# A change to a kernel

A Trainium2 kernel in raw Bass. Each change is traced through the code before it is run; then its result is given, and at the end why.

## The inputs

From the reference program:

~~~python
kernel_name = 'mk_lm_tower_d1_tok_ids1024_r4_fee1c9'
_drawn_inputs = setup_inputs
def setup_inputs(seed: int=0):
    np.random.seed(seed)
    _w = jnp.asarray
    def _rec_inputs():
        import jax
        import jax.numpy as jnp
        _rk = jax.random.key(seed)
        x = jax.random.randint(jax.random.fold_in(_rk, 1), (8, 256), 0, 31993, jnp.int32)
        return x
    x = _rec_inputs()
    def _L0_tok_setup():
        import jax, jax.numpy as jnp
        import numpy as np
        VOCAB_SIZE = 8000
        EMBED_DIM = 256
        def _trunc_normal(key, shape, lo=-3.0, hi=3.0):
            return jax.random.truncated_normal(key, lo, hi, shape, dtype=jnp.float32)
        key = jax.random.key(seed)
        k_x, k_w = jax.random.split(key)
        x = jax.random.randint(k_x, (4, 512), 0, VOCAB_SIZE, dtype=jnp.int64 if jax.config.read('jax_enable_x64') else jnp.int32)
        embeddings = _trunc_normal(k_w, (VOCAB_SIZE, EMBED_DIM))
        return {'x': x, 'embeddings': embeddings}
    _L0_tok_all = _L0_tok_setup()
    _L0_tok_in = {k: v for k, v in _L0_tok_all.items() if k in ('embeddings',)}
    del _L0_tok_all
    def _L0_attn_setup():
        import jax, jax.numpy as jnp
        import numpy as np
        N_HEADS = 16
        def _rotate_half(t):
            shp = t.shape
            t2 = t.reshape(*shp[:-1], shp[-1] // 2, 2)
            return jnp.stack((-t2[..., 1], t2[..., 0]), axis=-1).reshape(shp)
        key = jax.random.key(seed)
        k1, k2, k3 = jax.random.split(key, 3)
        B, N, D = (2, 512, 256)
        x = jax.random.normal(k1, (B, N, D), dtype=jnp.float32)
        w_qkv = jax.random.normal(k2, (D, 3 * D), dtype=jnp.float32) * D ** (-0.5)
        w_proj = jax.random.normal(k3, (D, D), dtype=jnp.float32) * D ** (-0.5)
        return {'x': x, 'w_qkv': w_qkv, 'w_proj': w_proj}
    _L0_attn_all = _L0_attn_setup()
    _L0_attn_in = {k: v for k, v in _L0_attn_all.items() if k in ('w_qkv', 'w_proj')}
    del _L0_attn_all
    def _L0_ffn_setup():
        import jax, jax.numpy as jnp
        import numpy as np
        B, S, H, E = (2, 2048, 256, 8)
        SCALE = 0.5
        key = jax.random.key(seed)
        k1, k2 = jax.random.split(key)
        x = jax.random.normal(k1, (B, S, H), dtype=jnp.float32)
        gate_w = jax.random.normal(k2, (E, H), dtype=jnp.float32) * 0.02
        coeff = SCALE * (1.0 + 0.05 * jnp.arange(E, dtype=jnp.float32))
        expert_w = coeff[:, None, None] * jnp.eye(H, dtype=jnp.float32)
        return {'x': x, 'gate_w': gate_w, 'expert_w': expert_w}
    _L0_ffn_all = _L0_ffn_setup()
    _L0_ffn_in = {k: v for k, v in _L0_ffn_all.items() if k in ('gate_w', 'expert_w')}
    del _L0_ffn_all
    return {'x': x, 'L0_tok_embeddings': _L0_tok_in['embeddings'], 'L0_attn_w_qkv': _L0_attn_in['w_qkv'], 'L0_attn_w_proj': _L0_attn_in['w_proj'], 'L0_ffn_gate_w': _L0_ffn_in['gate_w'], 'L0_ffn_expert_w': _L0_ffn_in['expert_w']}
def setup_inputs(seed=0):
    import zlib
    import numpy as np
    out = dict(_drawn_inputs(seed))
    spreads = {}
    factors = {}
    for name, (base, spread) in spreads.items():
        noise = np.random.default_rng([zlib.crc32(name.encode()), seed]).standard_normal(out[name].shape)
        drawn = base * np.exp(spread * noise) if base else spread * noise
        out[name] = jnp.asarray(drawn.astype(out[name].dtype))
    for name, factor in factors.items():
        out[name] = (out[name] * factor).astype(out[name].dtype)
    return out
~~~

## The kernel

This version passes the check below. Parts that the changes do not touch are left out, as marked.

~~~python
from contextlib import ExitStack
import numpy as np
import concourse.bass as bass
from concourse import mybir
F32 = mybir.dt.float32
F32R = mybir.dt.float32r
I32 = mybir.dt.int32
U32 = mybir.dt.uint32
ALU = mybir.AluOpType
ACT = mybir.ActivationFunctionType
AX = mybir.AxisListType
P = 128
# ... lines 13 to 15 left out
N_EXP = 8
STACKS = 3
VALS = 3
ROUTED = 6
BLOCKS = ROUTED * 2 + N_EXP - 1
PAIRS = (BLOCKS + 1) // 2
REGION = (ROUTED * 2 + 1) * P
NOWHERE = 1 << 30
def rope_tables(n, hd):
# ... lines 25 to 29 left out
    both = np.stack([cos, sin], axis=1).astype(np.float32)
    return np.ascontiguousarray(both.reshape(n // P, P, 2, hd).transpose(1, 0, 2, 3))
def position_tables(n_rows):
# ... lines 33 to 35 left out
    flat = [e, e * REGION - 1, np.arange(ROUTED * 2) * P, (e[None, :] <= e[:, None]).reshape(-1), j,
            (j[:, None] * P + e[None, :] * REGION).reshape(-1), e * n_rows]
    flat = np.concatenate(flat)[None, :].repeat(P, 0)
    return np.ascontiguousarray(np.concatenate([flat, p + 1, p + P * np.arange(ROUTED * 2)[None, :]], 1).astype(np.float32))
def tower(nc, x, emb, w_qkv, w_proj, gate_w, expert_w, rope, ramp, out):
    NB, N, _ = out.shape
    V, D = emb.shape
    HD = rope.shape[3]
    NH = D // HD
    NT = N // P
    C = D // P
    GROUPS = NH // 4
    SCALE = float(HD) ** -0.5
    KS = 3 * HD
    KM = KS + 2
    assert NT == 2 and C == 2 and NH == 16 and HD == 16 and NB % 2 == 0
    with ExitStack() as ctx:
# ... lines 53 to 56 left out
        def sem(name):
            return ctx.enter_context(nc.semaphore(name))
        rope_sb = sb("rope_sb", [P, NT, 2, HD])
        tables = sb("tables", [P, ramp.shape[1]])
        at = np.cumsum([0, N_EXP, N_EXP, ROUTED * NT, N_EXP * N_EXP, BLOCKS, BLOCKS * N_EXP, N_EXP, 1, ROUTED * NT])
        ramp_sb, tab_start, tab_full, tab_lower, tab_block, tab_row, tab_column, tab_next, tab_ids = [
            tables[:, int(a):int(z)] for a, z in zip(at, at[1:])]
# ... lines 64 to 76 left out
        ids = sb("ids", [P, NB * NT], I32)
        h0 = sb("h0", [P, NB * NT, D])
# ... lines 79 to 85 left out
        ROW = 2 * D + 4
        with ExitStack() as late:
            def over(name, shape, dt=F32):
                return late.enter_context(nc.sbuf_tensor(name, shape, dt))
            blank = over("blank", [P, ROW])
            blank_at = over("blank_at", [P, N_EXP], U32)
            n_rows = over("n_rows", [P, N_EXP])
            fuller = over("fuller", [P, N_EXP, ROUTED * NT])
# ... lines 94 to 107 left out
            block_column = over("block_column", [P, BLOCKS], I32)
            result = [over(f"result{i}", [P, 2, D]) for i in range(2)]
            res = over("res", [P, NT, D])
        rope_a = sb("rope_a", [P, NT, 2 * NH, HD])
        rope_b = sb("rope_b", [P, NT, 2 * NH, HD])
        qk = sb("qk", [P, NT, 4, HD, 8])
        parts = sb("parts", [P, 2, 4, N], F32R)
        Q_LOW, Q_HIGH, K_HIGH, K_LOW = range(4)
        with nc.sbuf_tensor("ew_raw", [P, C, N_EXP * D], F32) as ew_raw:
            pass
        late_stacks = sb("late_stacks", [P, 8, 2, N], F32R)
        stacks = [sb(f"stacks{i}", [P, 8, 2, N], F32R) for i in range(2)] + [late_stacks]
        vals = [sb(f"vals{i}", [P, NT, NH, STRIP]) for i in range(VALS)]
        block_high = [stacks[0][:, 2 * i, :, :].rearrange("p j n -> p (j n)") for i in range(2)]
        block_low = [stacks[0][:, 2 * i + 1, :, :].rearrange("p j n -> p (j n)") for i in range(2)]
        neg_max = sb("neg_max", [P, 2, NT, 8])
# ... lines 124 to 130 left out
        o_rs = sb("o_rs", [P, NT, NH])
        o_n = sb("o_n", [P, NT, NH, HD])
# ... lines 133 to 145 left out
        ends = [tab_start] + [sb(f"ends{b}", [P, N_EXP])[:, :] for b in range(ROUTED)]
        row_no = sb("row_no", [P, NT])
        row_at = sb("row_at", [P, ROUTED, NT], U32)
# ... lines 149 to 156 left out
        wide_raw = ew_raw[:, :, :].rearrange("p c n -> p (c n)")
        fetched = [[wide_raw[:, (2 * i + j) * ROW:(2 * i + j + 1) * ROW] for j in range(2)] for i in range(3)]
        sorted_rows = nc.dram_tensor("sorted_rows", [N_EXP * REGION, ROW], F32, kind="Internal").ap()
# ... lines 160 to 169 left out
        ids_in, rope_in, wp_in, ew_in, gw_in = map(sem, "ids_in rope_in wp_in ew_in gw_in".split())
        wqkv_in = [sem(f"wqkv_in{c}") for c in range(C)]
        gathered = [sem(f"gathered{b}") for b in range(NB)]
        h_zero, filled, pool_filled, ident_ok, identr_ok = map(sem, "h_zero filled pool_filled ident_ok identr_ok".split())
        wqkv_h_ok, wqkv_l_ok, wp_h_ok, wp_l_ok = map(sem, "wqkv_h_ok wqkv_l_ok wp_h_ok wp_l_ok".split())
        ew_h_ok, ew_l_ok, gw_h_ok, gw_l_ok = map(sem, "ew_h_ok ew_l_ok gw_h_ok gw_l_ok".split())
        f_stats, f_moments, f_var, f_rstd, f_normed = map(sem, "f_stats f_moments f_var f_rstd f_normed".split())
        xt_ps, xh_ok, xl_ok, v_ps, v_ok, qk_ps = map(sem, "xt_ps xh_ok xl_ok v_ps v_ok qk_ps".split())
        roped, rotated, qkt_ps, qkh_ok, qkl_ok, ones_ok = map(
            sem, "roped rotated qkt_ps qkh_ok qkl_ok ones_ok".split())
        ones_in = sem("ones_in")
        stack_in = sem("stack_in")
        s_ps, max_ok, mh_ok, ml_ok, mt_ps, mt_ok = map(sem, "s_ps max_ok mh_ok ml_ok mt_ps mt_ok".split())
        m_in = [sem("m_in0"), sem("m_in1")]
        t_ps, exp_ok, o_ps, o_ok = map(sem, "t_ps exp_ok o_ps o_ok".split())
        ot_ps, ors_ok, on_ok, ont_ps, oh_ok, ol_ok, proj_ps, h1_ok = map(
            sem, "ot_ps ors_ok on_ok ont_ps oh_ok ol_ok proj_ps h1_ok".split())
        g_stats, g_moments, g_var, g_rstd, g_normed, base_ok = map(
            sem, "g_stats g_moments g_var g_rstd g_normed base_ok".split())
        yt_ps, yh_ok, yl_ok, gate_ps, gate_ok, gatet_ps, score_ok, top_ok, at_ok, mask_ok = map(
            sem, "yt_ps yh_ok yl_ok gate_ps gate_ok gatet_ps score_ok top_ok at_ok mask_ok".split())
        exp_ps, acc_ok, res_ok, out_ok = map(sem, "expert_ps acc_ok res_ok out_ok".split())
# ... lines 192 to 198 stand in the diff
        routed_out = [sem("routed_out0"), sem("routed_out1")]
        SLOTS = 16
        VISITS = 8
        UNITS = 8
        FRONT = dict(stats=-8, norm=-6, x=-5, x_low=-4, qk0=-3, qk1=-1, rotate0=-2, rotate1=0, t0=1, low0=2, t1=3, low1=4, v=5)
        EARLY = dict(stats=-8, norm=-6, x=-5, x_low=-4, qk0=-3, qk1=-2, rotate0=-2, rotate1=-1, t0=0, low0=1, t1=1, low1=2, v=3)
        SECOND = dict(stats=-13, norm=-13, x=-12, x_low=-11, qk0=-10, qk1=-9, rotate0=-9, rotate1=-8, t0=-6, low0=-5, t1=-5,
# ... lines 206 to 211 stand in the diff
            return k < 4
        def front(k, what):
# ... lines 214 to 220 stand in the diff
            return 0 <= b + k < NB
        def steps(step):
            for b in range(-3, NB + 2):
                step(b, b % 2)
        def front_bank(k, t):
            return e_bank if early(k) and t == 1 else f_bank
        def first(b):
            return b == -2
        def second(b):
            return b == -1
        def score_pair(b, v):
            return t_pair if b == 0 and v % 2 else s_pair
        def maxima_slot(b):
            return 9 if b < 3 else 11
        def place(h):
            return 64 * (h % 2), h // 2
        def head(h):
            return 8 * (h % 2) + h // 2
        expert_banks = [e_bank, f_bank] + s_bank
        turn_bank = [f_bank, e_bank]
# ... lines 241 to 249 stand in the diff
        def fetches(m):
            return sum(16 * len(blocks_of(i)) for i in range(m % 3, m + 1, 3))
# ... lines 252 to 261 stand in the diff
            if value > 0:
                engine.wait_ge(semaphore, value)
        block = ctx.enter_context(nc.Block())
        @block.sync
        def _(sp):
            sp.sem_inc(out_ok, 16)
            sp.dma_start(ids[:, :], x).then_inc(ids_in, 16)
            for c in range(C):
                sp.dma_start(wqkv_raw[:, c, :], w_qkv[c * P:(c + 1) * P, :]).then_inc(wqkv_in[c], 16)
            sp.dma_start(rope_sb[:, :, :, :], rope).then_inc(rope_in, 16)
            sp.dma_start(tables[:, :], ramp).then_inc(rope_in, 16)
            sp.dma_start(gw_raw[:, :, :], gate_w).then_inc(gw_in, 16)
# ... lines 274 to 280 stand in the diff
                    r = 64 * half + KS
                    sp.dma_start(stacks[b % STACKS][r:r + 2, 4 * u:4 * u + 4, 0, :].bitcast(F32),
                                 max_rows[8 * half:8 * half + 8, u, :].bitcast(F32)).then_inc(m_in[u], 16)
            def restack(b):
                wait(sp, qkl_ok, b * NT + NT)
# ... lines 286 to 303 stand in the diff
                    sp.wait_ge(routed_out[(m - 3) % 2], sent(m - 3))
                for j in blocks_of(m):
                    row = sp.value_load(block_row[0:1, j:j + 1], min_val=0, max_val=N_EXP * REGION - P)
                    sp.dma_start(fetched[m % 3][j % 2], sorted_rows[bass.ds(row, P), :]).then_inc(block_in[m % 3], 16)
            def store(b):
# ... lines 309 to 319 stand in the diff
                    maximum(b + 1, 0)
# ... lines 321 to 326 stand in the diff
            def ones_rows(i):
# ... lines 328 to 334 stand in the diff
            for m in (PAIRS - 2, PAIRS - 1):
                sp.wait_ge(routed_out[m % 2], sent(m))
        @block.gpsimd
        def _(pool):
            g = nc.gpsimd
            pool.sem_inc(res_ok, 1)
            g.memset(ident[:, :], 0.0).then_inc(pool_filled, 1)
# ... lines 342 to 354 left out
                g.tensor_scalar(row_ids[b % 2], tab_ids[:, b * NT:(b + 1) * NT].rearrange("p (t o) -> p t o", o=1)
                                .broadcast_to([P, NT, ROW - 2 * D]), 0.0, None, ALU.add).then_inc(row_ids_ok, 1)
            def send_rows(b):
                wait(pool, row_at_ok, b + 1)
                wait(pool, row_ids_ok, b + 1)
                wait(pool, base_ok, b + 1)
                for t in range(NT):
# ... lines 362 to 373 stand in the diff
            def send_results(m):
                wait(pool, block_ok, m + 1)
                for j in blocks_of(m):
                    g.indirect_dma_start(out.rearrange("b n d -> (b n) d"),
                                         bass.IndirectOffsetOnAxis(ap=fetched[m % 3][j % 2][:, 2 * D:2 * D + 1].bitcast(U32), axis=0),
                                         result[m % 2][:, j % 2, :], None, bounds_check=NB * N - 1,
                                         oob_is_err=False).then_inc(routed_out[m % 2], 16)
            def gather(b):
                for j in range(b * NT, (b + 1) * NT):
                    pool.wait_ge(h_zero, b + 1)
                    g.indirect_dma_start(h0[:, j, :], None, emb, bass.IndirectOffsetOnAxis(ap=ids[:, j:j + 1], axis=0),
# ... lines 385 to 406 left out
            def finish(b):
                wait(pool, acc_ok, (b - ROUTED) * 16 + 17)
                wait(pool, out_ok, (b - ROUTED) * 16 + 16)
                g.tensor_tensor(res[:, :, :], acc[:, 0, :, :], acc[:, 1, :, :], ALU.add).then_inc(res_ok, 1)
            def expert_weights(ks):
                for k in ks:
                    pool.wait_ge(ew_h_ok, k + 1)
                    w = slice(k % 4 * 2 * D, (k % 4 + 1) * 2 * D)
                    g.tensor_tensor(ew_l[:, k // 4, w], ew_raw[:, k // 4, w], ew_h[:, k // 4, w].bitcast(F32),
                                    ALU.subtract).then_inc(ew_l_ok, 1)
# ... lines 417 to 420 left out
            def step(b, p):
                for s in range(SLOTS):
                    g_at = SLOTS * b + s
# ... lines 424 to 426 left out
                    for k in batches(front, "stats", g_at):
                        f_rs_of(k)
                    for k in batches(post, "stats", g_at):
                        g_rs_of(k)
                    for k in batches(post, "g_norm", g_at):
                        residuals(k)
                    for k in range(ROUTED):
                        if g_at == place_at(k):
                            number_rows(k)
                            send_rows(k)
                            if k == ROUTED - 1:
                                send_blanks()
# ... lines 439 to 445 stand in the diff
                    if s == 6 and b == -2:
                        gather(2)
                        gather(3)
                    if s == 6 and b in (-1, 0):
                        gather(2 * b + 6)
# ... lines 451 to 458 stand in the diff
            gather(1)
            steps(step)
        @block.tensor
        def _(pe):
            mm = nc.tensor.matmul
            tr = nc.tensor.transpose
# ... lines 465 to 496 left out
            def qk_transpose(b, t):
# ... lines 498 to 500 left out
                    wait(pe, roped, b * 2 * NT + 2 * NT)
                else:
                    wait(pe, qkh_ok, b * NT + 1)
                    wait(pe, qkl_ok, b * NT + 1)
                wait(pe, rotated, b * NT + t + 1)
                for i in range(4):
# ... lines 507 to 522 stand in the diff
                wait(pe, ml_ok, b * 2 + u + 1)
                for t in range(NT):
                    m = tr(o_bank[0:16, N + t * P:N + (t + 1) * P].bitcast(F32R),
                           max_parts[:, u, t, :, :, :].rearrange("p i a j -> p (i a j)"), ident_r[:, :])
# ... lines 527 to 538 stand in the diff
            def t_scores_tile(b, v, half, c):
                r, pair = place(2 * v + half)
                m = mm(t_pair[:, half, c * N:(c + 1) * N], stacks[b % STACKS][r:r + KM, pair, 1, c * P:(c + 1) * P],
                       stacks[b % STACKS][r:r + KM, pair, 0, :], start=True, stop=True)
                if c == NT - 1:
                    m.then_inc(t_ps, 1)
            def visit(b, v):
# ... lines 546 to 553 stand in the diff
                        if here(b, 1):
                            scores_tile(b + 1, v, 1 - half, i)
            def outs_free(b, g):
                if g == 0:
                    wait(pe, mt_ok, b * 2 + 2)
                elif here(b, 1):
                    wait(pe, mt_ok, b * 2 + 3)
                else:
                    wait(pe, o_ok, b * GROUPS + g)
            def outputs(b, g):
                wait(pe, exp_ok, b * NH + 4 * g + 4)
# ... lines 565 to 574 left out
            def o_transpose(b, t):
# ... lines 576 to 578 left out
                elif not last(b):
# ... lines 580 to 583 left out
            def on_transpose(b):
                wait(pe, on_ok, b * NT + NT)
                for c in range(C):
                    for t in range(NT):
                        k = (c * NT + t) * P
                        m = tr(m_bank[:, k:k + P],
                               o_n[:, t, c * NH // C:(c + 1) * NH // C, :].rearrange("p h d -> p (h d)"), ident[:, :])
# ... lines 591 to 604 left out
            def gate(b, p):
# ... lines 606 to 618 left out
            def experts(b, p, n):
                banks, k = expert_banks, b - ROUTED
                u, t = n // NT, n % NT
                if k == 0 and n == 0:
                    wait(pe, block_ok, PAIRS)
# ... lines 624 to 628 left out
            def count_places(b):
# ... lines 630 to 632 left out
                    pe.wait_ge(every_ok, 1)
                    wait(pe, qkl_ok, 4 * NT)
                wait(pe, row_at_ok, b)
                wait(pe, mask_ok, b * NT + NT)
                mm(e_bank[:, 0:N_EXP], upper[:, :], mask[:, p, 0, :], start=True, stop=True)
                mm(e_bank[:, N_EXP:2 * N_EXP], upper[:, :], mask[:, p, 1, :], start=True, stop=False)
                mm(e_bank[:, N_EXP:2 * N_EXP], every[:, :], mask[:, p, 0, :], start=False, stop=True)
# ... lines 640 to 646 stand in the diff
                    wait(pe, v_ok, NB)
                if m == 1:
                    wait(pe, row_at_ok, ROUTED)
                for j in blocks_of(m):
                    for c in range(C):
                        k = (j % 2 * C + c) * P
                        i = tr(turn_bank[m % 2][:, k:k + P], fetched[m % 3][j % 2][:, c * P:(c + 1) * P], ident[:, :])
                i.then_inc(bt_ps, 1)
# ... lines 655 to 665 stand in the diff
                                lambda c: ew_h[:, c, bass.ds(w, D)], lambda c: ew_l[:, c, bass.ds(w, D)])
                i.then_inc(block_ps, 1)
            def step(b, p):
                for s in range(SLOTS):
                    g_at = SLOTS * b + s
                    if s % 2 == 0:
                        visit(b, s // 2)
                    if here(b, 0) and s == 3:
                        max_transpose(b, 1)
                    if here(b, 1) and s == maxima_slot(b + 1):
                        max_transpose(b + 1, 0)
                    for k in batches(post, "o1", g_at):
                        if not last(k):
# ... lines 679 to 681 left out
                    for k in batches(post, "proj", g_at):
                        if last(k):
# ... lines 684 to 686 left out
                    for k in batches(post, "gate", g_at):
                        gate(k, k % 2)
                    for k in batches(post, "gate_t", g_at):
# ... lines 690 to 700 left out
                    if here(b, -1) and s == 1:
                        outputs(b - 1, 3)
                    if here(b, 0) and s in (5, 9, 13):
                        outputs(b, (s - 5) // 4)
                    for k in range(ROUTED):
                        if g_at == place_at(k):
                            count_places(k)
# ... lines 708 to 714 stand in the diff
                    for k in batches(post, "o0", g_at):
                        o_transpose(k, 0)
                        if last(k):
                            o_transpose(k, 1)
                    for k in batches(post, "proj", g_at):
                        if not last(k):
                            out_project(k)
# ... lines 722 to 726 left out
        def _(act):
# ... lines 728 to 732 left out
            def values(b):
                wait(act, v_ps, b + 1)
                copy(vals[b % VALS][:, :, :, 0:HD], f_bank[:, :].rearrange("p (t h d) -> p t h d", t=NT, h=NH)).then_inc(v_ok, 1)
# ... lines 736 to 743 left out
            def exp(b, v):
                if v % 2 == 0:
                    wait(act, o_ps, b * GROUPS + v // 2 - 1)
                for half in range(2):
                    wait(act, t_ps, b * NH + 2 * v + half + 1)
                    nc.scalar.activation(probs[:, (2 * v + half) % RING, :, :].rearrange("p c n -> p (c n)"), t_pair[:, half, :],
# ... lines 750 to 761 left out
            def block_top(m):
                n = len(blocks_of(m)) * D
# ... lines 764 to 769 left out
            def expert_weights(k):
                if k == 0:
                    act.wait_ge(ew_in, 16)
                w = slice(k % 4 * 2 * D, (k % 4 + 1) * 2 * D)
                copy(ew_h[:, k // 4, w], ew_raw[:, k // 4, w]).then_inc(ew_h_ok, 1)
            def step(b, p):
                for s in range(SLOTS):
                    g_at = SLOTS * b + s
                    if here(b, 0) and s % 2 == 0:
                        exp(b, s // 2)
                    if here(b, 0) and s == 3:
                        max_row(b, 1)
                    if here(b, -1) and s == 1:
# ... lines 783 to 785 left out
                    if here(b, 0) and s in (6, 10, 14):
# ... lines 787 to 794 left out
                    if here(b, 1) and s == maxima_slot(b + 1):
                        max_row(b + 1, 0)
                    for k in batches(post, "y", g_at):
                        y_high(k, k % 2)
                    for k in batches(post, "gate", g_at):
                        gate_row(k)
# ... lines 801 to 808 stand in the diff
                        act.wait_ge(gw_in, 16)
                        copy(gw_parts[:, :, 0, :], gw_raw[:, :, :]).then_inc(gw_h_ok, 1)
            for c in range(C):
                act.wait_ge(wqkv_in[c], 16)
                copy(wqkv_h[:, c, :], wqkv_raw[:, c, :]).then_inc(wqkv_h_ok, 1)
            act.wait_ge(filled, VALS)
            steps(step)
        @block.vector
        def _(dve):
            v = nc.vector
            def norm_stats(b, src, st, mv, stats, moments):
                for t in range(NT):
                    v.bn_stats(st[:, t, :], src(t)).then_inc(stats, 1)
                for t in range(NT):
                    wait(dve, stats, b * NT + t + 1)
# ... lines 824 to 837 left out
            def rotate(b, t):
# ... lines 839 to 841 left out
                src = front_bank(b, t)[:, :].rearrange("p (h d) -> p h d", d=HD)
                cos = rope_sb[:, t, 0:1, :].broadcast_to([P, 2 * NH, HD])
                v.tensor_tensor(rope_a[:, t, :, :], src, cos, ALU.mult).then_inc(roped, 1)
                swap = front_bank(b, t)[:, :].rearrange("p (h i two) -> p h i two", two=2, i=HD // 2)[:, :, :, ::-1]
                sin = rope_sb[:, t, 1:2, :].broadcast_to([P, 2 * NH, HD]).rearrange("p h (i two) -> p h i two", two=2)
                v.tensor_tensor(rope_b[:, t, :, :].rearrange("p h (i two) -> p h i two", two=2), swap, sin,
                                ALU.mult).then_inc(roped, 1)
            def qk_low(b, t):
                wait(dve, qkh_ok, b * NT + t + 1)
                v.tensor_tensor(parts[:, :, Q_LOW:K_LOW + 1:K_LOW - Q_LOW, t * P:(t + 1) * P].rearrange("p i k n -> p k i n"),
                                front_bank(b, t)[:, :].rearrange("p (k i n) -> p k i n", k=2, i=2),
# ... lines 853 to 865 stand in the diff
                v.tensor_tensor(max_parts[:, u, :, :, 1, :], whole,
                                max_parts[:, u, :, :, 0, :].bitcast(F32), ALU.subtract).then_inc(ml_ok, 1)
            def o_norm(b, t):
                wait(dve, ot_ps, b * NT + t + 1)
                o = strips_bank(b, t)[:, :].rearrange("p (h s) -> p h s", s=STRIP)
                v.reciprocal(o_rs[:, t, :], o[:, :, HD]).then_inc(ors_ok, 1)
                wait(dve, ors_ok, b * NT + t + 1)
                v.tensor_tensor(o_n[:, t, :, :], o[:, :, 0:HD],
                                o_rs[:, t, :].rearrange("p (h o) -> p h o", o=1).broadcast_to([P, NH, HD]),
                                ALU.mult).then_inc(on_ok, 1)
            def o_low(b):
# ... lines 877 to 880 left out
            def residual(b):
# ... lines 882 to 896 left out
            def y_low(b, p):
# ... lines 898 to 901 left out
            def choose(b, p):
                wait(dve, gatet_ps, b + 1)
                both = m_bank[:, N:N + NT * 2 * N_EXP].rearrange("p (t a e) -> p t e a", t=NT, a=2)
                v.tensor_reduce(score[:, :, :], both, AX.X, ALU.add).then_inc(score_ok, 1)
# ... lines 906 to 914 left out
            def find_rows(b):
# ... lines 916 to 926 left out
                v.tensor_reduce(row_no[:, :], placed[:, :, :], AX.X, ALU.add).then_inc(row_no_ok, 1)
                wait(dve, row_no_ok, b + 1)
                v.tensor_copy(row_at[:, b, :], row_no[:, :]).then_inc(row_at_ok, 1)
            def plan_blocks():
# ... lines 931 to 935 left out
                wait(dve, ends_ok, ROUTED)
                v.tensor_scalar(blank_at[:, :], ends[ROUTED], tab_next, None, ALU.add).then_inc(blank_at_ok, 1)
                v.tensor_tensor(n_rows[:, :], ends[ROUTED], tab_start, ALU.subtract).then_inc(plan_ok, 1)
                dve.wait_ge(plan_ok, 1)
                v.tensor_tensor(fuller[:, :, :], per_expert(n_rows[:, :], ROUTED * NT),
                                tab_full.rearrange("p (o k) -> p o k", o=1).broadcast_to([P, N_EXP, ROUTED * NT]),
                                ALU.is_gt).then_inc(plan_ok, 1)
                dve.wait_ge(plan_ok, 2)
                v.tensor_reduce(n_blocks[:, :], fuller[:, :, :], AX.X, ALU.add).then_inc(plan_ok, 1)
                dve.wait_ge(plan_ok, 3)
                v.tensor_tensor(lower[:, :, :], tab_lower.rearrange("p (a e) -> p a e", e=N_EXP),
                                n_blocks[:, :].rearrange("p (o e) -> p o e", o=1).broadcast_to([P, N_EXP, N_EXP]),
                                ALU.mult).then_inc(plan_ok, 1)
                dve.wait_ge(plan_ok, 4)
                v.tensor_reduce(block_end[:, :], lower[:, :, :], AX.X, ALU.add).then_inc(plan_ok, 1)
                dve.wait_ge(plan_ok, 5)
                v.tensor_tensor(block_start[:, :], block_end[:, :], n_blocks[:, :], ALU.subtract).then_inc(plan_ok, 1)
                v.tensor_tensor(ended[:, :, :], per_block(block_end[:, :]), block_no, ALU.is_le).then_inc(plan_ok, 1)
                dve.wait_ge(plan_ok, 6)
                v.tensor_tensor(begun[:, :, :], per_block(block_start[:, :]), block_no, ALU.is_le).then_inc(plan_ok, 1)
                v.tensor_scalar(shift[:, :], block_start[:, :], -float(P), n_rows[:, 0:1], ALU.mult, ALU.subtract).then_inc(plan_ok, 1)
                dve.wait_ge(plan_ok, 8)
                v.tensor_tensor(owner[:, :, :], begun[:, :, :], ended[:, :, :], ALU.subtract).then_inc(plan_ok, 1)
                dve.wait_ge(plan_ok, 9)
                v.tensor_tensor(first_row[:, :, :], tab_row.rearrange("p (j e) -> p j e", e=N_EXP), per_block(shift[:, :]),
                                ALU.add).then_inc(plan_ok, 1)
                dve.wait_ge(plan_ok, 11)
                v.tensor_tensor(owned_row[:, :, :], first_row[:, :, :], owner[:, :, :], ALU.mult).then_inc(plan_ok, 1)
                v.tensor_tensor(owned_column[:, :, :], owner[:, :, :], per_block(tab_column), ALU.mult).then_inc(plan_ok, 1)
                dve.wait_ge(plan_ok, 12)
                v.tensor_reduce(row_sum[:, :], owned_row[:, :, :], AX.X, ALU.add).then_inc(plan_ok, 1)
                dve.wait_ge(plan_ok, 14)
                v.tensor_scalar(block_row[:, :], row_sum[:, :], n_rows[:, 0:1], None, ALU.add).then_inc(plan_ok, 1)
                v.tensor_reduce(column_sum[:, :], owned_column[:, :, :], AX.X, ALU.add).then_inc(plan_ok, 1)
                dve.wait_ge(plan_ok, 16)
                v.tensor_copy(block_column[:, :], column_sum[:, :]).then_inc(plan_ok, 1)
            def block_rest(m):
                n = len(blocks_of(m)) * D
# ... lines 974 to 977 left out
            def block_result(m):
                n = len(blocks_of(m))
# ... lines 980 to 982 left out
                both = wide_raw[:, 2 * (m % 3) * ROW:2 * (m % 3 + 1) * ROW].rearrange("p (j r) -> p j r", j=2)
                v.tensor_tensor(result[m % 2][:, 0:n, :], s_bank[m % 2][:, 0:n * D].rearrange("p (j d) -> p j d", d=D),
                                both[:, 0:n, D:2 * D], ALU.add).then_inc(block_ok, 1)
            def select(b, p, n):
                banks, k = expert_banks, b - ROUTED
# ... lines 988 to 1004 left out
            def weights_low(w_l, raw, w_h, done):
                v.tensor_tensor(w_l, raw, w_h.bitcast(F32), ALU.subtract).then_inc(done, 1)
# ... lines 1007 to 1013 left out
            def step(b, p):
                for s in range(SLOTS):
                    g_at = SLOTS * b + s
                    if here(b, 1) and s % 2:
                        maximum(b + 1, s // 2)
                        if s == 7:
                            max_split(b + 1, 0)
# ... lines 1021 to 1027 stand in the diff
                    if here(b, -2) and not routed(b - 2) and s > 0 and unit_in(b, s - 1) is not None:
                        select(b - 2, p, unit_in(b, s - 1))
                    for k in batches(front, "stats", g_at):
                        f_norm_a(k)
                        if k == 0:
                            qkv_weights_low()
                    for k in batches(front, "norm", g_at):
# ... lines 1035 to 1042 left out
                    for t in range(NT):
                        for k in batches(front, f"low{t}", g_at):
                            qk_low(k, t)
                    for t in range(NT):
                        for k in batches(post, f"norm{t}", g_at):
                            o_norm(k, t)
                    for k in batches(post, "o_low", g_at):
# ... lines 1050 to 1056 stand in the diff
                    for k in batches(post, "choose", g_at):
                        choose(k, k % 2)
                    for k in range(ROUTED):
                        if g_at == place_at(k):
                            find_rows(k)
                            if k == ROUTED - 1:
                                plan_blocks()
# ... lines 1064 to 1070 stand in the diff
                v.memset(h0[:, b * NT:(b + 1) * NT, :], 0.0).then_inc(h_zero, 1)
            v.memset(ones[:, :], 1.0).then_inc(ones_ok, 1)
            dve.wait_ge(ident_ok, 1)
            v.tensor_copy(ident_r[:, :], ident[:, :]).then_inc(identr_ok, 1)
            for i in range(VALS):
                v.memset(vals[i][:, :, :, HD:STRIP], 0.0).then_inc(h_zero, 1)
            dve.wait_ge(h_zero, NB + VALS)
            for i in range(VALS):
                v.memset(vals[i][:, :, :, HD:HD + 1], 1.0).then_inc(filled, 1)
            steps(step)
def kernel(x, L0_tok_embeddings, L0_attn_w_qkv, L0_attn_w_proj, L0_ffn_gate_w, L0_ffn_expert_w):
# ... lines 1082 to 1087 left out
    arrays = {
# ... lines 1089 to 1093 left out
        "expert_w": rows(np.asarray(L0_ffn_expert_w).transpose(2, 0, 1).reshape(d, -1)),
# ... lines 1095 to 1104 left out
~~~

## The check

Each version is built for the chip and then run in the instruction-level simulator with its race detector on. The run must end, and the outputs must be finite and agree with the reference within bounds. A version can fail by a data race, a semaphore race, a deadlock, NaN or inf, wrong values, a read of memory that it has not written, or a refusal by the build. The simulator fills memory that was never written with NaN and refuses most reads of bytes that still belong to an earlier tile.

## Change 1, to the kernel above

~~~diff
--- before.py
+++ after.py
@@ -192,7 +192,8 @@
         upper_ok, every_ok, blank_ok, row_ids_ok = map(sem, "upper_ok every_ok blank_ok row_ids_ok".split())
         place_ps, place_ok, placed_ok, ends_ok, row_no_ok, row_at_ok = map(
             sem, "place_ps place_ok placed_ok ends_ok row_no_ok row_at_ok".split())
-        blank_at_ok, plan_ok, blanks_out = map(sem, "blank_at_ok plan_ok blanks_out".split())
+        blank_at_ok, plan_ok, blanks_out, more_blanks_out = map(
+            sem, "blank_at_ok plan_ok blanks_out more_blanks_out".split())
         rows_out = [sem("rows_out0"), sem("rows_out1")]
         block_in = [sem(f"block_in{i}") for i in range(3)]
         bt_ps, bh_ok, bl_ok, block_ps, block_ok = map(sem, "bt_ps bh_ok bl_ok block_ps block_ok".split())
@@ -206,6 +207,7 @@
                       low1=-4, v=-3)
         POST = dict(o0=2, o1=4, norm0=3, norm1=5, on=6, o_low=7, proj=8, residual=9, stats=10, g_norm=11,
                     y=12, y_low=13, gate=14, gate_t=15, choose=15)
+        QUICK = dict(POST, o_low=6, proj=7, residual=8, stats=8, g_norm=9, y=10, y_low=10, gate=11, gate_t=12, choose=12)
         LAST = dict(o0=2, o1=2, norm0=3, norm1=3, on=4, o_low=5, proj=6, residual=7, stats=7, g_norm=8,
                     y=9, y_low=10, gate=11, gate_t=12, choose=12)
         def early(k):
@@ -214,7 +216,7 @@
             table = SECOND if k == 1 else EARLY if early(k) else FRONT
             return SLOTS * (k - 2) + table[what]
         def post(k, what):
-            return SLOTS * (k + 1) + (LAST if last(k) else POST)[what]
+            return SLOTS * (k + 1) + (LAST if last(k) else QUICK if k == ROUTED - 1 else POST)[what]
         def batches(when, what, g):
             return [k for k in range(NB) if when(k, what) == g]
         def here(b, k):
@@ -241,9 +243,12 @@
         def routed(b):
             return b < ROUTED
         def place_at(b):
-            return SLOTS * (b + 2) + 2
+            return SLOTS * (b + 1) + 13 if b == ROUTED - 1 else SLOTS * (b + 2) + 2
+        TURNS = (5, 7, 9, 11, 13, 15, 16, 17, 18, 19, 20)
         def turn_at(m):
-            return SLOTS * (NB - 1) + 11 + m
+            return SLOTS * (NB - 1) + TURNS[m]
+        def product_at(m):
+            return turn_at(m + 1)
         PLAN = 17
         def blocks_of(m):
             return range(2 * m, min(2 * m + 2, BLOCKS))
@@ -252,10 +257,12 @@
         def sent(m):
             return sum(16 * len(blocks_of(i)) for i in range(m % 2, m + 1, 2))
         def unit_in(b, s):
-            slots = tuple(range(6, 14)) if b == NB else tuple(range(0, NH, 2))
+            slots = tuple(range(4, 12)) if b == NB else tuple(range(0, NH, 2))
             return slots.index(s) if s in slots else None
         def last(b):
             return b == NB - 1
+        def tight(b):
+            return b in (ROUTED - 1, NB - 1)
         def strips_bank(b, t):
             return t_bank[0] if last(b) and t == 1 else m_bank
         def wait(engine, semaphore, value):
@@ -274,7 +281,6 @@
             for b in range(2):
                 sp.wait_ge(gathered[b], 16 * NT)
             sp.dma_start(wp_raw, w_proj.rearrange("(c p) n -> p c n", p=P)).then_inc(wp_in, 16)
-            sp.dma_start(ew_raw[:, :, :], expert_w).then_inc(ew_in, 16)
             def maximum(b, u):
                 wait(sp, mt_ok, b * 2 + u + 1)
                 for half in range(2):
@@ -286,18 +292,24 @@
                 wait(sp, t_ps, (b - STACKS) * NH + NH)
                 for half in range(2):
                     r = 64 * half
-                    both = stacks[b % STACKS][r:r + HD, :, :, :].bitcast(F32)
+                    both = stacks[b % STACKS][r:r + KS:3, :, :, :].bitcast(F32)
                     sp.dma_start(both.rearrange("d j k n -> d j (k n)"),
                                  parts[:, half, Q_HIGH:K_HIGH + 1, :].bitcast(F32)).then_inc(stack_in, 16)
                     for i, (q_part, k_part) in enumerate(((Q_LOW, K_HIGH), (Q_HIGH, K_LOW))):
                         for k, part in enumerate((q_part, k_part)):
-                            at = r + (i + 1) * HD
-                            sp.dma_start(stacks[b % STACKS][at:at + HD, :, k, :].bitcast(F32),
+                            sp.dma_start(stacks[b % STACKS][r + i + 1:r + KS:3, :, k, :].bitcast(F32),
                                          parts[:, half, part, :].bitcast(F32)).then_inc(stack_in, 16)
+            def send_blanks():
+                sp.wait_ge(blank_ok, 2)
+                sp.wait_ge(blank_at_ok, 1)
+                for e in range(N_EXP // 2, N_EXP):
+                    row = sp.value_load(blank_at[0:1, e:e + 1], min_val=0, max_val=N_EXP * REGION - P)
+                    sp.dma_start(sorted_rows[bass.ds(row, P), :], blank[:, :]).then_inc(more_blanks_out, 16)
             def fetch(m):
                 if m == 0:
                     sp.wait_ge(plan_ok, PLAN)
-                    sp.wait_ge(blanks_out, 16 * N_EXP)
+                    sp.wait_ge(blanks_out, 16 * N_EXP // 2)
+                    sp.wait_ge(more_blanks_out, 16 * N_EXP // 2)
                     for i in range(2):
                         sp.wait_ge(rows_out[i], 16 * NT * ROUTED // 2)
                 if m >= 3:
@@ -309,11 +321,11 @@
                 wait(sp, res_ok, b - ROUTED + 2)
                 sp.dma_start(out[b].rearrange("(t p) d -> p t d", p=P), res[:, :, :]).then_inc(out_ok, 16)
             def step(b, p):
+                if b == NB - 2:
+                    wait(sp, t_ps, b * NH)
+                    sp.dma_start(ew_raw[:, :, :], expert_w).then_inc(ew_in, 16)
                 if here(b, 0):
                     maximum(b, 1)
-                if b == 0:
-                    sp.wait_ge(ew_l_ok, 8)
-                    ones_rows(2)
                 if here(b, 2):
                     restack(b + 2)
                 if here(b, 1):
@@ -321,6 +333,8 @@
                 if b == NB - 1:
                     for m in range(PAIRS):
                         fetch(m)
+                if b == NB - 2:
+                    send_blanks()
                 if here(b, -2) and not routed(b - 2):
                     store(b - 2)
             sp.wait_ge(ones_ok, 1)
@@ -328,7 +342,7 @@
                 for half in range(2):
                     r = 64 * half + KS
                     sp.dma_start(stacks[i][r:r + 2, :, 1, :].bitcast(F32), ones[:, :]).then_inc(ones_in, 16)
-            for i in range(2):
+            for i in range(STACKS):
                 ones_rows(i)
             steps(step)
             sp.wait_ge(out_ok, 16 * (NB - ROUTED + 1))
@@ -362,12 +376,13 @@
                     g.indirect_dma_start(sorted_rows, bass.IndirectOffsetOnAxis(ap=row_at[:, b, t:t + 1], axis=0),
                                          rows[b % 2][:, t, :], None, bounds_check=N_EXP * REGION - 1,
                                          oob_is_err=False).then_inc(rows_out[b % 2], 16)
-            def send_blanks():
+            def make_blank():
                 g.memset(blank[:, 0:2 * D], 0.0).then_inc(blank_ok, 1)
                 g.memset(blank[:, 2 * D:ROW].bitcast(I32), NOWHERE).then_inc(blank_ok, 1)
+            def send_blanks():
                 pool.wait_ge(blank_ok, 2)
                 pool.wait_ge(blank_at_ok, 1)
-                for e in range(N_EXP):
+                for e in range(N_EXP // 2):
                     g.indirect_dma_start(sorted_rows, bass.IndirectOffsetOnAxis(ap=blank_at[:, e:e + 1], axis=0),
                                          blank[:, :], None, bounds_check=N_EXP * REGION - 1,
                                          oob_is_err=False).then_inc(blanks_out, 16)
@@ -439,7 +454,7 @@
                     if s == 0 and here(b, -3) and not routed(b - 3):
                         finish(b - 3)
                     for m in range(PAIRS):
-                        if g_at == turn_at(m) + 1:
+                        if g_at == product_at(m):
                             send_results(m)
                     if s == 8 and b == -1:
                         upper_triangle()
@@ -451,8 +466,10 @@
                         gather(2 * b + 7)
                     if s == 6 and b == -1:
                         gate_weights()
-                    if s % 2 and b == -1:
-                        expert_weights([s // 2])
+                    if b == NB - 2 and s >= 8:
+                        expert_weights([s - 8])
+                    if b == NB - 2 and s == 0:
+                        make_blank()
                 if b == NB + 1:
                     finish(b - 2)
             gather(0)
@@ -507,16 +524,15 @@
                     m = tr(front_bank(b, t)[:, i * P:(i + 1) * P], qk[:, t, i, :, :].rearrange("p d j -> p (d j)"),
                            ident[:, :])
                 m.then_inc(qkt_ps, 1)
-            def scores_wait(b, v, half):
+            def scores_wait(b, v):
                 if v == 0:
                     wait(pe, stack_in, b * 160 + 160)
-                done = 2 * v - 2 if b == 0 else b * NH + 2 * v
-                wait(pe, max_ok, done - half)
+                wait(pe, max_ok, v - 1 if b == 0 else b * VISITS + v)
             def scores_tile(b, v, half, t):
                 r, pair = place(2 * v + half)
                 m = mm(score_pair(b, v)[:, half, t * N:(t + 1) * N], stacks[b % STACKS][r:r + KS, pair, 0, t * P:(t + 1) * P],
                        stacks[b % STACKS][r:r + KS, pair, 1, :], start=True, stop=True)
-                if t == NT - 1:
+                if half == 0 and t == NT - 1:
                     m.then_inc(s_ps, 1)
             def max_transpose(b, u):
                 wait(pe, o_ok, (b - 1) * GROUPS + (4 if u else 1 if maxima_slot(b) == 9 else 2))
@@ -527,12 +543,10 @@
                 m.then_inc(mt_ps, 1)
             def t_scores_wait(b, v, half):
                 if v == 0 and b == 0:
-                    pe.wait_ge(ones_in, 64)
+                    pe.wait_ge(ones_in, 96)
                     pe.wait_ge(wp_l_ok, 1)
                     pe.wait_ge(gw_l_ok, 1)
-                    pe.wait_ge(max_ok, NH)
-                if v == 0 and b == 2:
-                    pe.wait_ge(ones_in, 96)
+                    pe.wait_ge(max_ok, VISITS)
                 if v % 4 == 0:
                     wait(pe, m_in[v // 4], b * 32 + 32)
                 wait(pe, exp_ok, b * NH + 2 * v + half - 1)
@@ -546,8 +560,8 @@
                 for half in range(2):
                     if here(b, 0):
                         t_scores_wait(b, v, half)
-                    if here(b, 1):
-                        scores_wait(b + 1, v, 1 - half)
+                    if here(b, 1) and half == 0:
+                        scores_wait(b + 1, v)
                     for i in range(NT):
                         if here(b, 0):
                             t_scores_tile(b, v, half, i)
@@ -640,7 +654,12 @@
                 for t in range(NT):
                     m = mm(e_bank[:, 2 * N_EXP:3 * N_EXP], every[:, :], mask[:, p, t, :], start=(t == 0), stop=(t == NT - 1))
                 m.then_inc(place_ps, 1)
+            columns = {}
             def turn_blocks(m):
+                if m == 0:
+                    pe.wait_ge(plan_ok, PLAN)
+                for j in blocks_of(m):
+                    columns[j] = pe.value_load(block_column[0:1, j:j + 1], min_val=0, max_val=(N_EXP - 1) * D)
                 wait(pe, block_in[m % 3], fetches(m))
                 wait(pe, bl_ok, m - 1)
                 if m == 0:
@@ -655,11 +674,11 @@
             def block_products(m):
                 if m == 0:
                     pe.wait_ge(ew_l_ok, 8)
-                    wait(pe, max_ok, NB * NH)
+                    wait(pe, max_ok, NB * VISITS)
                 wait(pe, bl_ok, m + 1)
                 wait(pe, block_ok, m - 1)
                 for j in blocks_of(m):
-                    w = pe.value_load(block_column[0:1, j:j + 1], min_val=0, max_val=(N_EXP - 1) * D)
+                    w = columns.pop(j)
                     i = product(s_bank[m % 2][:, j % 2 * D:(j % 2 + 1) * D],
                                 lambda c: block_high[m % 2][:, (j % 2 * C + c) * P:(j % 2 * C + c + 1) * P],
                                 lambda c: block_low[m % 2][:, (j % 2 * C + c) * P:(j % 2 * C + c + 1) * P],
@@ -708,7 +727,8 @@
                     for m in range(PAIRS):
                         if g_at == turn_at(m):
                             turn_blocks(m)
-                        if g_at == turn_at(m) + 1:
+                    for m in range(PAIRS):
+                        if g_at == product_at(m):
                             block_products(m)
                     if here(b, -2) and not routed(b - 2) and unit_in(b, s) is not None:
                         experts(b - 2, p, unit_in(b, s))
@@ -801,8 +821,8 @@
                     for m in range(PAIRS):
                         if g_at == turn_at(m):
                             block_top(m)
-                    if second(b) and s % 2:
-                        expert_weights(s // 2)
+                    if b == NB - 2 and s >= 8:
+                        expert_weights(s - 8)
                     if first(b) and s == 4:
                         act.wait_ge(wp_in, 16)
                         copy(wp_h[:, :, :], wp_raw).then_inc(wp_h_ok, 1)
@@ -853,13 +873,12 @@
                                 parts[:, :, Q_HIGH:K_HIGH + 1, t * P:(t + 1) * P].rearrange("p i k n -> p k i n").bitcast(F32),
                                 ALU.subtract).then_inc(qkl_ok, 1)
             def maximum(b, k):
-                for half in (1, 0):
-                    wait(dve, s_ps, b * NH + 2 * k + 2 - half)
-                    v.tensor_reduce(neg_max[:, k // 4, :, 4 * half + k % 4],
-                                    score_pair(b, k)[:, half, :].rearrange("p (t n) -> p t n", t=NT), AX.X, ALU.max,
-                                    negate=True).then_inc(max_ok, 1)
+                wait(dve, s_ps, b * VISITS + k + 1)
+                v.tensor_reduce(neg_max[:, k // 4, :, :].rearrange("p t (i j) -> p i t j", i=2)[:, :, :, k % 4],
+                                score_pair(b, k)[:, :, :].rearrange("p i (t n) -> p i t n", t=NT), AX.X, ALU.max,
+                                negate=True).then_inc(max_ok, 1)
             def max_split(b, u):
-                wait(dve, max_ok, b * NH + 8 * u + 8)
+                wait(dve, max_ok, b * VISITS + 4 * u + 4)
                 whole = neg_max[:, u, :, :].rearrange("p t (i j) -> p t i j", i=2)
                 v.tensor_copy(max_parts[:, u, :, :, 0, :], whole).then_inc(mh_ok, 1)
                 wait(dve, mh_ok, b * 2 + u + 1)
@@ -1021,7 +1040,7 @@
                     if here(b, 0) and s == 0:
                         max_split(b, 1)
                     for k in batches(post, "stats", g_at):
-                        if not last(k):
+                        if not tight(k):
                             g_norm_a(k)
                     for k in batches(post, "g_norm", g_at):
                         g_norm_b(k)
@@ -1050,7 +1069,7 @@
                         o_low(k)
                     for k in batches(post, "residual", g_at):
                         residual(k)
-                        if last(k):
+                        if tight(k):
                             g_norm_a(k)
                     for k in batches(post, "y_low", g_at):
                         y_low(k, k % 2)
@@ -1064,7 +1083,7 @@
                     for m in range(PAIRS):
                         if g_at == turn_at(m):
                             block_rest(m)
-                        if g_at == turn_at(m) + 1:
+                        if g_at == product_at(m):
                             block_result(m)
             dve.sem_inc(acc_ok, 1)
             for b in range(NB):
~~~

### Trace

1. The hunks in order.
- Semaphores: `more_blanks_out` is added.
- Schedule: `QUICK` for batch 5. `place_at(5)` = 16·6+13 = 109. `TURNS`/`product_at` replace consecutive turns. `unit_in` moves to slots 4..11. `tight` is added.
- SP: the `ew_raw` load moves from the start to step 6. The block `sp.wait_ge(ew_l_ok, 8); ones_rows(2)` at b == 0 goes, and `ones_rows` runs for all three stacks up front.
- SP: restack rows interleave with step 3. `send_blanks` stores half the blanks, and `fetch(0)` waits on both halves.
- Pool: `make_blank` at step 6 slot 0, half the blanks, `expert_weights` at step 6 slots 8..15.
- PE: `s_ps`/`max_ok` count visits instead of halves, and columns are loaded in `turn_blocks`.
- ACT: `expert_weights` at step 6. DVE: one maximum per visit, and `tight` in two places.

2. Do the new score counts agree? PE visits half 0 then 1 and scores half 1 then 0. The increment sits on `half == 0 and t == NT - 1`, the last matmul of the visit, and matmuls complete in program order per the Trainium skill's TensorE page. DVE waits `b * VISITS + k + 1`. PE waits `b * VISITS + v` before refilling the single pair. For b = 0 the pair alternates, and v - 1 covers visit v-2. `max_split` waits 8b+4u+4, and `block_products` waits 64. These match 8 increments a batch.

3. Is the new reduce well shaped? The input `p i t n` is [128,2,2,256] and is reduced over n. The output `p i t` is [128,2,2]. Element (i,t) lands at column 4i+k%4, the same place as the old `4 * half + k % 4`. It has one PSUM input and an SBUF output, which is legal for VectorE.

4. Do interleaved stack rows still contract properly? r:r+48:3, r+1:r+48:3 and r+2:r+48:3 name 16 rows each and cover 48. Both operands use the same order, and the ones rows stay at r+48 and r+49. Increments are 2·(1+4)·16 = 160, equal to the wait. `ones_in` reaches 3·2·16 = 96, equal to PE's wait. The partition step is in dim 0 of a DMA, where the DMA page places partitions.

5. `ew_raw` is 2·2048·4 = 16 KiB and is released before `late_stacks` (8·2·256·4 = 16 KiB) is allocated, so they share bytes. Is stacks[2] finished when the load starts? It serves batches 2 and 5. SP at step 6 waits `t_ps` ≥ 96, which is every t-score of batches 0..5. That load is ordered.

6. Late tensors reuse `rope_a` and the buffers after it. `blank` (2064 bytes) falls within `rope_a` (4096). The last rotate is batch 7 at g = 80, before step 6. The reader of `rope_a` is in left-out lines. The plan tensors written from g = 109 on lie over `rope_a` and `rope_b`; `result` and `res` after them reach `qk` and `parts`. DVE has by then taken batch 7's `s_ps`, which PE raised after its `stack_in` wait, so restack's reads are over.

7. SP blanks: partition 0 of `blank_at` is e·REGION-1+count+1, so the 128-row block starts at the first free row. The maximum is 7·1664+1536 = 13184 = 8·1664-128, the stated bound. The halves give 64 and 64, the awaited counts. Blank rows are disjoint from routed rows.

8. Turns: BLOCKS = 19 and PAIRS = 10. `product_at(9)` uses TURNS[10] = 20, which exists. At a shared slot PE turns m+1 and then multiplies m. DVE takes result(m) and then rest(m+1). turn(m+1) needs `bl_ok` m, made one turn earlier, and fetch(m+1) needs only results(m-2). No cycle appears. Experts start at step 8 slot 4, behind product 9 in PE order, and wait for `block_ok` 10.

9. QUICK: PE does proj at 7 and y at 10, gate 11, gate_t 12. DVE does residual 8 with `g_norm_a` after it, choose 12, `find_rows` 13. Each consumer is at or after its producer's slot.

10. The removed `sp.wait_ge(ew_l_ok, 8)` had a second use: it kept SP's fetches, which write `wide_raw`, the same `ew_raw`, behind Pool's subtractions that read it. Does anything replace it? SP's remaining waits before `fetch(2)` are `mt_ok` 16 in `maximum(7, 1)`, `plan_ok`, `blanks_out`, `more_blanks_out` and `rows_out`. The `m >= 3` wait skips m = 2.

11. Where is Pool relative to those? In slot 13 of step 6 the `place_at(k)` loop runs first: `send_rows(5)`, then `send_blanks()`. Only later in that slot comes `expert_weights([5])`, and slots 14 and 15 bring k = 6 and 7. So Pool's contributions to `rows_out` and `blanks_out` precede k = 5, 6, 7 and prove nothing about them. k = 0..4 precede `send_rows`, which also waits for row ids made on Pool, so those are covered.

12. Bytes: k = 5 reads `ew_raw[:, 1, 512:1024]`, flat 2560..3072, and k = 6 reads 3072..3584. `fetch(2)` writes blocks 4 and 5 at 4·516..6·516 = 2064..3096. It overlaps both. Fetches 0 and 1 end at 2064 and meet only k ≤ 4.

13. Could `mt_ok` 16 imply Pool's progress? It needs PE's `max_transpose(7, 1)`, DVE's `max_split(7, 1)` and ACT's row copy, all at step 7 slots 0..3. ACT's own `ew_h` copies come before that on ACT, so they are covered. Pool only consumes `ew_h_ok`. `ew_l_ok` aside, the printed Pool work of step 6 that others wait for (`make_blank`, the row and blank sends, batch 5's `g_rs_of`, `residuals`) comes before k = 5. `ew_l_ok` is awaited only by PE in `block_products(0)`, at step 7 slot 7, and that gates SP only from `fetch(3)`, through `routed_out`. No printed chain orders k = 5 or 6 before `fetch(2)`.

14. The Pool read and the SP DMA write of flat 2560..3096 are thus unordered. In time Pool may well finish first, so values could come out right, but a detector of unordered accesses would report it. Other hunks count out. The forecast is a data race on `ew_raw`. The residual doubt is an ordering in the left-out lines.

Verdict before the run: it fails with a data race (chance of passing: 22 in 100).

### Result

The version failed with a data race.

~~~text
RaceCondition: Single-core race (core 0)
WRITE(ew_raw) without proper synchronization with prior op READ(ew_raw) which is Pool instruction #108, but this WRITE is only synchronized with Pool instructions through #101. The current op is SDMA packets on HWDGE queue of SP (qSPDynamicHW) engines 0,1,2,3,4,5,6,7,8,9,10,11,12,13,14,15 (#134 on engine 0).
Prior Instruction I-830 :  PL TensorTensor wait:S[ew_h_ok]>=6 out=[dt.float32r@ew_l_set+2560:[[4096, 128], [1, 512]]] in=[dt.float32@ew_raw_set+2560:[[4096, 128], [1, 512]], dt.float32@ew_h_set+2560:[[4096, 128], [1, 512]]] op=AluOpType.subtract  update:S[ew_l_ok]++1
Current Instruction I-344 :  SP DMACopy out=[dt.float32@ew_raw_set+2064:[[4096, 128], [1, 516]], R64[SP_bcreg0_lo:SP_bcreg0_hi]] in=[dt.float32@sorted_rows_set:R[SP_tmp_342][[516, 128], [1, 516]], R64[SP_bcreg0_lo:SP_bcreg0_hi]] queue=qSPDynamicHW mode=Copy oob_is_err=True cce_op=AluOpType.bypass single_packet=False ant_dge_precooked=True  update:S[block_in2]+=16
~~~

## Trying a fix

Steps 10 to 14 found it: I-830, Pool #108, is k = 5 at 2560; I-344, SP's `fetch(2)` at 2064, is synchronized with Pool only through #101. The repair must restore `ew_l_ok` ≥ 8, placed before `fetch(2)`, since fetches 0 and 1 meet only covered chunks.

~~~diff
--- before.py
+++ after.py
@@ -313,4 +313,6 @@
                     for i in range(2):
                         sp.wait_ge(rows_out[i], 16 * NT * ROUTED // 2)
+                if m == 2:
+                    sp.wait_ge(ew_l_ok, 8)
                 if m >= 3:
                     sp.wait_ge(routed_out[(m - 3) % 2], sent(m - 3))
~~~

Pool raises `ew_l_ok` once per chunk, so 8 covers k = 5, 6 and 7; each subtraction awaits its `ew_h_ok`, which covers ACT's reads too. All later fetches follow on SP. No deadlock appears: Pool reaches k = 7 in step 6 without a fetched block, and `ew_in` comes earlier on SP. The remaining risk is a race or a wrong value in the later turns, products or experts, which the first report hid. Chance of passing: 79 in 100.

The patched version passed the check.

The pass confirms that the awaited count closes the race and that no second fault stood behind it in the check; the patched version was not run on a chip. The patch cures the fault. It keeps the late load and split blanks, and lets fetches 0 and 1 start early. What it gives up is `fetch(2)` starting before k = 7 ends. The count need not be 8, as the try says it must: the fetched blocks end at 6·516 = 3096 and k = 7 reads 3584..4096, which no fetch writes, so `ew_l_ok` ≥ 7 would order every read that a fetch overwrites; that count was not run. The same wait in `fetch(0)` would also close it, with more order than needed.

## Why change 1 failed

The deciding rule is that a DMA write into a buffer has to be ordered after each read of the old bytes. It comes from the message; the Trainium skill's architecture overview also calls unsynchronised concurrent access to one memory a real hazard.

Before the change, SP ran `sp.wait_ge(ew_l_ok, 8)` at b == 0. The change removed it together with `ones_rows(2)` and moved the subtractions to step 6.

On a chip, a late Pool would subtract from fetched rows and spoil `ew_l`; whether it ever runs that late is not run.

The trace in hindsight. The trace's forecast was right. Steps 10 to 13 decided it, naming the k = 5 read and `fetch(2)`; 2064, 2560 and 3096 recount correctly.

Step 10 is incomplete: "SP's remaining waits before `fetch(2)` are" omits, after the load, `mt_ok` 14 and 15, `blank_ok` and `blank_at_ok`. None covers k = 5.

Step 8 says `bl_ok` m is "made one turn earlier"; turn m+1 waits for the count left by `block_rest(m-1)`, two turns earlier.

Step 11's cover for k = 0 to 4 fits the message: one row-id instruction at #101, two row sends and four blanks give #108 for k = 5, a likely count because lines are left out. The patched version rests on that cover for fetches 0 and 1, and it passed. Steps 6 and 13 also leaned on left-out lines.

To carry over. When a wait is deleted along with the work beside it, list every later access that it also ordered, here DMA writes into a reused buffer. A semaphore raised by earlier work on the reading engine does not cover reads issued after that work.
